# A change to a kernel

A Trainium2 kernel in Tile for eight cores. Each change is traced through the code before it is run; then its result is given, and at the end why.

## The inputs

From the reference program:

~~~python
kernel_name = 'mk_sandwich_d1_jaxref_r4_da72ca'
_drawn_inputs = setup_float32
def setup_float32(seed: int=0):
    np.random.seed(seed)
    _w = jnp.asarray
    def _L0_attn_setup():
        import jax, jax.numpy as jnp
        import numpy as np
        DIM = 256
        DIM_HEAD = 64
        HEADS = DIM // DIM_HEAD
        B, N = (2, 512)
        LN_EPS = 1e-05
        RMS_EPS = 1e-08
        def _rmsnorm(x, gamma):
            d = x.shape[-1]
            norm = jnp.linalg.norm(x, axis=-1, keepdims=True) * d ** (-0.5)
            return x / jnp.maximum(norm, RMS_EPS) * gamma
        def _layernorm(x, gamma, beta):
            mu = jnp.mean(x, axis=-1, keepdims=True)
            var = jnp.var(x, axis=-1, keepdims=True)
            return (x - mu) * jax.lax.rsqrt(var + LN_EPS) * gamma + beta
        key = jax.random.key(0)
        ks = jax.random.split(key, 8)
        s = DIM ** (-0.5)
        return {'x': jax.random.normal(ks[0], (B, N, DIM), dtype=jnp.float32), 'ln_gamma': jnp.ones((DIM,), jnp.float32), 'ln_beta': jnp.zeros((DIM,), jnp.float32), 'q_gamma': jnp.ones((DIM_HEAD,), jnp.float32), 'k_gamma': jnp.ones((DIM_HEAD,), jnp.float32), 'w_q': jax.random.normal(ks[1], (DIM, DIM), jnp.float32) * s, 'w_k': jax.random.normal(ks[2], (DIM, DIM), jnp.float32) * s, 'w_v': jax.random.normal(ks[3], (DIM, DIM), jnp.float32) * s, 'w_o': jax.random.normal(ks[4], (DIM, DIM), jnp.float32) * s, 'b_o': jnp.zeros((DIM,), jnp.float32)}
    _L0_attn_in = _L0_attn_setup()
    def _L0_ffn_setup():
        import jax, jax.numpy as jnp
        import numpy as np
        B, S, H, E = (2, 2048, 256, 8)
        SCALE = 0.5
        key = jax.random.key(0)
        k1, k2 = jax.random.split(key)
        x = jax.random.normal(k1, (B, S, H), dtype=jnp.float32)
        gate_w = jax.random.normal(k2, (E, H), dtype=jnp.float32) * 0.02
        coeff = SCALE * (1.0 + 0.05 * jnp.arange(E, dtype=jnp.float32))
        expert_w = coeff[:, None, None] * jnp.eye(H, dtype=jnp.float32)
        return {'x': x, 'gate_w': gate_w, 'expert_w': expert_w}
    _L0_ffn_in = _L0_ffn_setup()
    _d = {'L0_attn_x': _L0_attn_in['x'], 'L0_attn_ln_gamma': _L0_attn_in['ln_gamma'], 'L0_attn_ln_beta': _L0_attn_in['ln_beta'], 'L0_attn_q_gamma': _L0_attn_in['q_gamma'], 'L0_attn_k_gamma': _L0_attn_in['k_gamma'], 'L0_attn_w_q': _L0_attn_in['w_q'], 'L0_attn_w_k': _L0_attn_in['w_k'], 'L0_attn_w_v': _L0_attn_in['w_v'], 'L0_attn_w_o': _L0_attn_in['w_o'], 'L0_attn_b_o': _L0_attn_in['b_o'], 'L0_ffn_gate_w': _L0_ffn_in['gate_w'], 'L0_ffn_expert_w': _L0_ffn_in['expert_w']}
    _x0 = _d['L0_attn_x']
    _d['L0_attn_x'] = jax.random.normal(jax.random.fold_in(jax.random.key(0), 1), (2, 2048, 256), dtype=_x0.dtype)
    del _x0
    return _d
def setup_float32(seed=0):
    import zlib
    import numpy as np
    out = dict(_drawn_inputs(seed))
    spreads = {'L0_attn_ln_gamma': (1.0, 0.2),
     'L0_attn_ln_beta': (0.0, 0.1),
     'L0_attn_q_gamma': (1.0, 0.2),
     'L0_attn_k_gamma': (1.0, 0.2),
     'L0_attn_b_o': (0.0, 0.1)}
    factors = {}
    for name, (base, spread) in spreads.items():
        noise = np.random.default_rng([zlib.crc32(name.encode()), seed]).standard_normal(out[name].shape)
        drawn = base * np.exp(spread * noise) if base else spread * noise
        out[name] = jnp.asarray(drawn.astype(out[name].dtype))
    for name, factor in factors.items():
        out[name] = (out[name] * factor).astype(out[name].dtype)
    return out
def setup_inputs():
    return {k: jnp.asarray(v).astype(jnp.bfloat16) for k, v in setup_float32(0).items()}
~~~

## The kernel

This version passes the check below.

~~~python
import numpy as np
from concourse import mybir
import concourse.bass as bass
from concourse.libnrt import (
    PhysicalAddress,
    get_dma_mask_from_physical,
    logical_to_physical_core_id,
)
F32 = mybir.dt.float32
BF = mybir.dt.bfloat16
U32 = mybir.dt.uint32
AF = mybir.ActivationFunctionType
ALU = mybir.AluOpType
POOL = mybir.EngineType.Pool
SP = mybir.EngineType.SP
P = 128
EPS = 1e-5
NT = 4
NH = 4
DH = 64
VW = NH * (DH + 1)
NE = 8
def input_shard_spec():
    return {"L0_attn_x": ("core_a", ("core_b", "hbm"), None)}
def _engines(ps, pd, taken, want):
    free = get_dma_mask_from_physical(ps, pd) & ~taken
    mine = [e for e in range(16) if free >> e & 1][:want]
    assert len(mine) == want
    return sum(1 << e for e in mine)
def _constants():
    import ml_dtypes
    gsel = np.zeros((8, 4, P))
    for j in range(4):
        for hh in range(2):
            gsel[2 * j + hh, j, hh * 64:(hh + 1) * 64] = 1.0
    b = ml_dtypes.bfloat16
    return np.eye(P).astype(b), gsel.reshape(8, -1).astype(b)
def kernel(tc, ins, outs):
    nc = tc.nc
    x = ins["L0_attn_x"]
    out = outs[0]
    from contextlib import ExitStack
    with ExitStack() as es:
        sb = es.enter_context(tc.tile_pool(name="sb", bufs=1))
        wk = es.enter_context(tc.tile_pool(name="wk", bufs=2))
        ps = es.enter_context(tc.tile_pool(name="ps", bufs=1, space=bass.MemoryType.PSUM))
        KW = 2 * 256
        VC = 2 * VW
        def kvtile(name):
            return sb.tile([P, KW + VC], BF, name=name)
        def kview(t):
            return t[:, 0:KW].rearrange("p (m k) -> p m k", m=2)
        def vview(t):
            return t[:, KW:KW + VC].rearrange("p (t h d) -> p t h d", t=2, h=NH)
        own = [kvtile(f"own{c}") for c in range(2)]
        remote = [[kvtile(f"rem{c}{i}") for i in range(3)] for c in range(2)]
        G = [sb.tile([P, 8, 256], BF, name=f"G{i}") for i in range(NT)]
        x_sb = sb.tile([P, NT, 256], BF, name="x_sb")
        wqkv = sb.tile([P, 3, 2, 256], BF, name="wqkv")
        ident_t = sb.tile([P, P], BF, name="ident")
        ident = ident_t[:]
        gsel = sb.tile([P, 4, P], BF, name="gsel")
        sel = sb.tile([P, 4, P], BF, name="sel")
        e0_t = sb.tile([P, P], BF, name="e0")
        e0 = e0_t[:]
        iota = sb.tile([P, NE, P], BF, name="iota")
        gb = sb.tile([4, P], BF, name="gb")
        gbf = sb.tile([P, 4], F32, name="gbf")
        qkg = sb.tile([8, 2, DH], BF, name="qkg")
        wo = sb.tile([P, 2, 256], BF, name="wo")
        gw = sb.tile([P, 256], BF, name="gw")
        bo = sb.tile([P, 256], BF, name="bo")
        ew = sb.tile([P, NE, 2, 256], BF, name="ew")
        eps2 = sb.tile([P, 1], F32, name="eps2")
        eps1 = sb.tile([P, 1], F32, name="eps1")
        rn = sb.tile([P, 512], BF, name="rn")
        mhalf = sb.tile([P, 4], F32, name="mhalf")
        cen = sb.tile([P, 2, 256], BF, name="cen")
        xc = sb.tile([P, NT, 256], F32, name="xc")
        xv = x[0].rearrange("(t p) f -> p t f", p=P)
        id_np, gs_np = _constants()
        id_d = nc.inline_tensor(id_np, name="ident_tab")
        gs_d = nc.inline_tensor(gs_np, name="gsel_tab")
        def wview(n):
            return ins[n].rearrange("(o p) i -> p o i", p=P)
        nc.vector.memset(rn[:], 0.0)
        nc.scalar.preload_act_table_set("natural_log_exp_and_others")
        nc.vector.memset(gsel[:], 0.0)
        nc.vector.memset(eps2[:], EPS * EPS)
        nc.vector.memset(eps1[:], EPS)
        nc.vector.memset(gw[:], 0.0)
        nc.vector.memset(bo[:], 0.0)
        nc.sync.dma_start(out=x_sb[:, 0:2, :], in_=xv[:, 0:2, :])
        nc.scalar.dma_start(out=ident, in_=id_d[:, :])
        nc.sync.dma_start(out=wqkv[:, 0], in_=wview("L0_attn_w_q"))
        nc.scalar.dma_start(out=wqkv[:, 1], in_=wview("L0_attn_w_k"))
        nc.sync.dma_start(out=x_sb[:, 2:4, :], in_=xv[:, 2:4, :])
        nc.scalar.dma_start(out=gb[0:2, :], in_=ins["L0_attn_ln_gamma"].rearrange("(i p) -> i p", p=P))
        nc.scalar.dma_start(out=gb[2:4, :], in_=ins["L0_attn_ln_beta"].rearrange("(i p) -> i p", p=P))
        nc.sync.dma_start(out=wqkv[:, 2], in_=wview("L0_attn_w_v"))
        nc.sync.dma_start(out=gsel[0:8].rearrange("p j c -> p (j c)"), in_=gs_d[:, :])
        nc.sync.dma_start(out=qkg[:, 0, :], in_=ins["L0_attn_q_gamma"].rearrange("(o d) -> o d", o=1).to_broadcast([8, DH]))
        nc.sync.dma_start(out=qkg[:, 1, :], in_=ins["L0_attn_k_gamma"].rearrange("(o d) -> o d", o=1).to_broadcast([8, DH]))
        nc.sync.dma_start(out=wo[:], in_=wview("L0_attn_w_o"))
        nc.sync.dma_start(out=gw[0:8, :], in_=ins["L0_ffn_gate_w"][:, :])
        nc.sync.dma_start(out=bo[0:1, :], in_=ins["L0_attn_b_o"].rearrange("(o d) -> o d", o=1))
        ewv = ins["L0_ffn_expert_w"].rearrange("e (o p) h -> p e o h", p=P)
        nc.sync.dma_start(out=ew[:, 0:4], in_=ewv[:, 0:4])
        nc.sync.dma_start(out=ew[:, 4:8], in_=ewv[:, 4:8])
        cc = es.enter_context(tc.collective(
            replica_groups=[list(range(8))],
            shared_outs=[t[:] for t in remote[0] + remote[1] + G],
            sems=8 + 2 * NT))
        sem_kv, sem_kvs = [cc.sems[0:2], cc.sems[2:4]], [cc.sems[4:6], cc.sems[6:8]]
        sem_g, sem_gs = cc.sems[8:8 + NT], cc.sems[8 + NT:]
        es.enter_context(tc.manual_schedule(engines={
            mybir.EngineType.PE, mybir.EngineType.Activation, mybir.EngineType.DVE, POOL}))
        nc.gpsimd.memset(mhalf[:], -0.5)
        for e in range(NE):
            nc.gpsimd.memset(iota[:, e, :], float(e))
        nc.vector.memset(sel[:], 0.0)
        self_ = sel[:].rearrange("p j c -> p (j c)")
        for hh in range(2):
            nc.vector.memset(self_[hh * 64:(hh + 1) * 64, hh:512:130], 1.0)
        nc.vector.memset(e0, 0.0)
        nc.vector.memset(e0_t[0:1, :], 1.0)
        for t in own:
            nc.vector.memset(vview(t)[:, :, :, DH:DH + 1], 1.0)
        wu = ps.tile([P, 512], F32, name="wu", tag="m", bufs=3)
        def warm(n, tag):
            w_ = ps.tile([P, 512], F32, name="wu", tag=tag, bufs=3 if tag == "m" else 1)
            for _ in range(n):
                nc.tensor.matmul(w_[:], lhsT=ident, rhs=sel[:].rearrange("p j c -> p (j c)"), start=True, stop=True)
        for _ in range(9):
            nc.tensor.matmul(wu[:], lhsT=rn[:, 0:128], rhs=rn[:], start=True, stop=True)
        def mtile(dt=F32):
            n = 512 if dt == F32 else 1024
            return ps.tile([P, n], dt, name="m", tag="m", bufs=3)
        z = sb.tile([P, NT, 256], BF, name="z")
        xnT = sb.tile([P, 2, 512], BF, name="xnT")
        qT = sb.tile([P, 2, 512], BF, name="qT")
        wqkT = sb.tile([P, 2, 512], BF, name="wqkT")
        wvT = sb.tile([P, 2, 256], BF, name="wvT")
        mv = sb.tile([P, NT, 2], F32, name="mv")
        lv = sb.tile([P, NT], F32, name="lv")
        rs = sb.tile([P, NT], F32, name="rs")
        nc.vector.memset(cen[:], -1.0 / 256)
        def stats01(c):
            for t in (2 * c, 2 * c + 1):
                st = wk.tile([P, 6], F32, name="st")
                nc.vector.bn_stats(st[:], x_sb[:, t, :])
                nc.vector.bn_aggr(mv[:, t, :], st[:])
        def rstd0(c):
            s = slice(2 * c, 2 * c + 2)
            nc.scalar.activation(lv[:, s], mv[:, s, 1], AF.Ln, scale=1.0 + EPS, bias=eps2[:])
            nc.scalar.activation(rs[:, s], lv[:, s], AF.Exp, scale=-0.5)
        def zmul(c):
            for t in (2 * c, 2 * c + 1):
                nc.vector.tensor_scalar(z[:, t, :], x_sb[:, t, :], mv[:, t, 0:1], rs[:, t:t + 1],
                                        op0=ALU.subtract, op1=ALU.mult)
        def ztrans(c):
            tp = [mtile(BF) for _ in range(2)]
            for i in range(2):
                for d in range(2):
                    nc.tensor.transpose(tp[i][:, d * 128:(d + 1) * 128],
                                        z[:, 2 * c + d, i * 128:(i + 1) * 128], ident)
            return tp
        def chunk(c):
            return slice(c * 256, (c + 1) * 256)
        def proj1(c, w):
            o = ps.tile([P, 2, 256], F32, name="proj", tag="m" if w else "O", bufs=3 if w else 1)
            for j in range(2):
                for i in range(2):
                    nc.tensor.matmul(o[:, j, :], lhsT=wqkT[:, i, (2 * w + j) * 128:(2 * w + j + 1) * 128],
                                     rhs=xnT[:, i, chunk(c)], start=(i == 0), stop=(i == 1))
            return o
        def vproj(c):
            vv = mtile()
            for d in range(2):
                for i in range(2):
                    nc.tensor.matmul(vv[:, d * 256:(d + 1) * 256],
                                     lhsT=xnT[:, i, (2 * c + d) * 128:(2 * c + d + 1) * 128], rhs=wvT[:, i, :],
                                     start=(i == 0), stop=(i == 1))
            return vv
        def vevac(c, vv, eng):
            o = vview(own[c])[:, :, :, 0:DH]
            i_ = vv[:].rearrange("p (t h d) -> p t h d", t=2, h=NH)
            if eng == "act":
                nc.scalar.copy(o, i_)
            else:
                nc.vector.tensor_copy(o, i_)
        def selmm(sq):
            ss = mtile()
            for n, j in enumerate((2, 3, 0, 1)):
                nc.tensor.matmul(ss[:, 0:256], lhsT=sel[:, j, :], rhs=sq[:, j, :], start=(n == 0), stop=(n == 3))
            return ss
        def clamp(ss):
            sc = wk.tile([8, 256], F32, name="sc")
            nc.vector.tensor_scalar(sc[:], ss[0:8, 0:256], 64.0 * 1e-16, None, op0=ALU.max)
            return sc
        def rnorm(c, sc):
            ls = wk.tile([8, 256], F32, name="ls")
            nc.scalar.activation(ls[:], sc[:], AF.Ln)
            nc.scalar.activation(rn[0:8, chunk(c)], ls[:], AF.Exp, scale=-0.5)
        def gselmm(c):
            rep = ps.tile([P, 4, 256], F32, name="rep", tag="S", bufs=2)
            for j in (2, 3, 0, 1):
                nc.tensor.matmul(rep[:, j, :], lhsT=gsel[:, j, :], rhs=rn[:, chunk(c)], start=True, stop=True)
            return rep
        sqs, qks = {}, {}
        for c_ in range(2):
            sqs[c_] = wk.tile([P, 4, 256], BF, name="sq")
            qks[c_] = wk.tile([P, 4, 256], BF, name="qks")
        def square(c, w, o):
            nc.scalar.activation(sqs[c][:, 2 * w:2 * w + 2, :], o[:], AF.Square)
        def evac(c, w, o):
            nc.vector.tensor_copy(qks[c][:, 2 * w:2 * w + 2, :], o[:])
        def mults(c, qk, rep):
            nc.vector.tensor_tensor(kview(own[c]), qk[:, 2:4, :], rep[:, 2:4, :], op=ALU.mult)
            nc.vector.tensor_tensor(qT[:, :, chunk(c)], qk[:, 0:2, :], rep[:, 0:2, :], op=ALU.mult)
        def xnevac(c, tp):
            nc.scalar.activation(xnT[:, 0, chunk(c)], tp[0][:, 0:256], AF.Identity, scale=gbf[:, 0:1], bias=gbf[:, 2:3])
            nc.vector.tensor_scalar(xnT[:, 1, chunk(c)], tp[1][:, 0:256], gbf[:, 1:2], gbf[:, 3:4],
                                    op0=ALU.mult, op1=ALU.add)
        def wtrans(ws):
            pt = ps.tile([P, 2, 2, 128], BF, name="pt", tag="S" if ws < 2 else "O", bufs=2 if ws < 2 else 1)
            for i in range(2):
                for o in range(2):
                    nc.tensor.transpose(pt[:, i, o, :], wqkv[:, ws, o, i * 128:(i + 1) * 128], ident)
            return pt
        wT4 = wqkT[:].rearrange("p i (w c) -> p i w c", w=2)
        def fold(pt):
            return pt[:].rearrange("p i o k -> p i (o k)")
        for o in range(2):
            blk = cen[:, o, o * 128:(o + 1) * 128]
            nc.vector.tensor_tensor(blk, blk, ident, op=ALU.add)
        ptk, ptq = wtrans(1), wtrans(0)
        gbp = mtile(BF)
        nc.tensor.transpose(gbp[:, 0:4], gb[:], ident_t[0:4, 0:4])
        ptv = wtrans(2)
        stats01(0)
        rstd0(0)
        nc.scalar.copy(wT4[:, :, 1, :], fold(ptk))
        nc.vector.tensor_copy(gbf[:], gbp[:, 0:4])
        zmul(0)
        tp0 = ztrans(0)
        xnevac(0, tp0)
        warm(4, "m")
        nc.vector.tensor_copy(wT4[:, :, 0, :], fold(ptq))
        stats01(1)
        nc.scalar.copy(wvT[:], fold(ptv))
        k0 = proj1(0, 1)
        square(0, 1, k0)
        q0 = proj1(0, 0)
        square(0, 0, q0)
        gq8 = sb.tile([8, DH], F32, name="gq8")
        nc.gpsimd.tensor_tensor(gq8[:], qkg[:, 0, :], qkg[:, 1, :], op=ALU.mult)
        nc.gpsimd.tensor_scalar(gq8[:], gq8[:], 8.0, None, op0=ALU.mult)
        gsq = gsel[0:8, 0:2, :].rearrange("p j (h d) -> p (j h) d", h=2)
        nc.gpsimd.tensor_tensor(gsq, gsq, gq8[:].unsqueeze(1).to_broadcast([8, 4, DH]), op=ALU.mult)
        rstd0(1)
        evac(0, 1, k0)
        warm(2, "m")
        ss0 = selmm(sqs[0])
        evac(0, 0, q0)
        sc0 = clamp(ss0)
        vv0 = vproj(0)
        rnorm(0, sc0)
        zmul(1)
        tp1 = ztrans(1)
        xnevac(1, tp1)
        rep0 = gselmm(0)
        vevac(0, vv0, "act")
        mults(0, qks[0], rep0)
        k1 = proj1(1, 1)
        q1 = proj1(1, 0)
        square(1, 1, k1)
        square(1, 0, q1)
        evac(1, 1, k1)
        evac(1, 0, q1)
        def exchange(c):
            src, dst = own[c], remote[c]
            for arm in tc.SwitchCoreId([POOL], n=256):
                lg = arm.logical
                base4 = lg - lg % 4
                me = lg % 4
                ps_ = int(arm) % 128
                def transfer(d, taken, want, sem):
                    pd = logical_to_physical_core_id(base4 + (me ^ d), arm.node_id_4, trn_type="TRN2")
                    pa = PhysicalAddress.from_phys(pd)
                    return bass.RemoteDMATransfer(
                        dma_engine_mask=_engines(ps_, pd, taken, want), srcs=[src[:]],
                        dsts=[bass.Dst(dst[d - 1][:], rid=pa.rid, pnc=pa.pnc, write_sem=sem.sem)])
                cc.remote_dma_fused([transfer(1, 0, 16, sem_kv[c][0])], local_sem=sem_kvs[c][0])
                cc.remote_dma_fused([transfer(2, 0xff00, 8, sem_kv[c][1]), transfer(3, 0x00ff, 8, sem_kv[c][1])],
                                    local_sem=sem_kvs[c][1])
            cc.wait_inc(sem_kv[c][0], 16, acquire=[dst[0][:]])
            cc.wait_inc(sem_kv[c][1], 16, acquire=[d[:] for d in dst[1:]])
        loc = own
        rem = remote[0] + remote[1]
        own0, own1, (par0, *far0), (par1, *far1) = own[0], own[1], remote[0], remote[1]
        runs = [(0, [own0, par0]), (1, [own0, par0]), (0, [own1, par1] + far0), (1, [own1, par1]),
                (0, far1), (1, far0 + far1),
                (2, [own0, own1, par0, par1] + far0 + far1), (3, [own0, own1, par0, par1] + far0 + far1)]
        steps, seen = [], {}
        for t, chunks in runs:
            left = sum(len(c) for u, c in runs if u == t) - seen.get(t, 0) - len(chunks)
            for n, kv in enumerate(chunks):
                end = None
                if n == len(chunks) - 1:
                    end = "final" if left == 0 else "add" if t in seen else "park"
                steps.append((t, kv, n == 0, end, t in seen))
            seen[t] = seen.get(t, 0) + len(chunks)
        oloc = [sb.tile([P, NH, DH + 1], F32, name=f"oloc{t}") for t in range(NT)]
        NS = len(steps)
        Sb, PPb, Ob = {}, {}, [None]
        def qk_mm(n):
            t, pair = steps[n][0:2]
            S = ps.tile([P, 2, 2, 2, 128], F32, name="S", tag="S", bufs=2)
            kt = kview(pair)
            for j in range(2):
                for m in range(2):
                    for r in range(2):
                        rows = slice(r * 64, (r + 1) * 64)
                        nc.tensor.matmul(S[:, r, j, m, :], lhsT=kt[rows, m, j * 128:(j + 1) * 128],
                                         rhs=qT[rows, m, t * 128:(t + 1) * 128], start=True, stop=True)
            Sb[n] = S
        def expo(n):
            pp = wk.tile([P, 2, 2, 2, 128], BF, name="pp", bufs=4)
            nc.scalar.activation(pp[:], Sb.pop(n)[:], AF.Exp)
            PPb[n] = pp
        def pv_mm(n):
            t, pair, first, end, parked = steps[n]
            pp = PPb.pop(n)
            if first:
                Ob[0] = ps.tile([P, 512], F32, name="O", tag="O")
            O = Ob[0]
            vt = vview(pair)
            for j in range(2):
                for h in range(NH):
                    nc.tensor.matmul(O[:, h * 65:(h + 1) * 65], lhsT=pp[:, h % 2, j, h // 2, :],
                                     rhs=vt[:, j, h, :], start=(first and j == 0 and h == 0),
                                     stop=(end is not None and j == 1 and h == 3), skip_group_check=True)
            Ov = O[:, 0:VW].rearrange("p (h d) -> p h d", h=NH)
            if end == "park":
                nc.vector.tensor_copy(oloc[t][:], Ov)
            elif end == "add":
                nc.vector.tensor_tensor(oloc[t][:], oloc[t][:], Ov, op=ALU.add)
            elif end == "final":
                g = ffn(t, O, oloc[t] if parked else None)
                bg.append([next(g) + 1, g, t])
        woT = sb.tile([P, 2, 256], BF, name="woT")
        ewT = sb.tile([P, NE, 2, 256], BF, name="ewT")
        gwT = sb.tile([P, 2, 8], BF, name="gwT")
        def prep():
            st = wk.tile([1, 6], F32, name="bst")
            nc.vector.bn_stats(st[:], bo[0:1, :])
            bmv = wk.tile([1, 2], F32, name="bmv")
            nc.vector.bn_aggr(bmv[:], st[:])
            nc.vector.tensor_scalar(bo[0:1, :], bo[0:1, :], bmv[:, 0:1], None, op0=ALU.subtract)
            tp = mtile(BF)
            for i in range(2):
                nc.tensor.transpose(tp[:, i * 128:(i + 1) * 128], gw[:, i * 128:(i + 1) * 128], ident)
            nc.vector.tensor_copy(gwT[:], tp[:, 0:256].rearrange("p (i k) -> p i k", i=2)[:, :, 0:8])
            yield 1
            tp = mtile()
            for i in range(2):
                for o in range(2):
                    nc.tensor.matmul(tp[:, i * 256:(i + 1) * 256], lhsT=wo[:, o, i * 128:(i + 1) * 128], rhs=cen[:, o, :],
                                     start=(o == 0), stop=(o == 1))
            nc.vector.tensor_copy(woT[:], tp[:].rearrange("p (i k) -> p i k", i=2))
            yield 1
            for e in range(0, NE, 2):
                tp = mtile(BF)
                for d in range(2):
                    for i in range(2):
                        for o in range(2):
                            c = (d * 4 + i * 2 + o) * 128
                            nc.tensor.transpose(tp[:, c:c + 128], ew[:, e + d, o, i * 128:(i + 1) * 128], ident)
                for d in range(2):
                    nc.vector.tensor_copy(ewT[:, e + d], tp[:, d * 512:(d + 1) * 512].rearrange("p (i k) -> p i k", i=2))
                yield 1
        done = [False]
        gaps = [[2, 1, 1, 1, 1, 0, 2, 0, 1, 1, 1, 1, 1, 0, 2],
                [2, 1, 1, 1, 1, 0, 1, 0, 1, 99] + [9] * 5,
                [2, 1, 1, 1, 1, 0, 99] + [9] * 8,
                [9] * 15]
        def ffn(t, oa, ol):
            gap = iter(gaps[t])
            def cp(o, i):
                if done[0]:
                    nc.scalar.copy(o, i)
                else:
                    nc.vector.tensor_copy(o, i)
            def rstd(src, eps, name):
                r = wk.tile([P, 1], F32, name=name + "r")
                if done[0]:
                    junk = wk.tile([P, 256], BF, name="junk")
                    ss_ = wk.tile([P, 1], F32, name=name + "q")
                    nc.scalar.activation(junk[:], src, AF.Square, accum_out=ss_[:])
                    l = wk.tile([P, 1], F32, name=name + "l")
                    nc.scalar.activation(l[:], ss_[:], AF.Ln, scale=1.0 / 256, bias=eps1[:] if eps is None else eps)
                    nc.scalar.activation(r[:], l[:], AF.Exp, scale=-0.5)
                    return r
                st = wk.tile([P, 6], F32, name=name + "s")
                nc.vector.bn_stats(st[:], src)
                mv_ = wk.tile([P, 2], F32, name=name + "m")
                nc.vector.bn_aggr(mv_[:], st[:])
                v = wk.tile([P, 1], F32, name=name + "v")
                nc.vector.tensor_scalar(v[:], mv_[:, 1:2], EPS if eps is None else eps, None, op0=ALU.add)
                nc.gpsimd.tensor_tensor(r[:], v[:], mhalf[:, 0:1], op=ALU.pow)
                return r
            t2 = wk.tile([P, NH, DH + 1], F32, name="t2")
            oav = oa[:, 0:VW].rearrange("p (h d) -> p h d", h=NH)
            if ol is None:
                nc.vector.tensor_copy(t2[:], oav)
            else:
                nc.vector.tensor_tensor(t2[:], oav, ol[:], op=ALU.add)
            rec = wk.tile([P, NH, 1], F32, name="rec")
            nc.vector.reciprocal(rec[:], t2[:, :, DH:DH + 1])
            on = wk.tile([P, NH, DH], BF, name="on")
            nc.vector.tensor_tensor(on[:], t2[:, :, 0:DH], rec[:].to_broadcast([P, NH, DH]), op=ALU.mult)
            yield next(gap)
            tp = mtile(BF)
            onf = on[:].rearrange("p h d -> p (h d)")
            for i in range(2):
                nc.tensor.transpose(tp[:, i * 128:(i + 1) * 128], onf[:, i * 128:(i + 1) * 128], ident)
            oT = wk.tile([P, 2, 128], BF, name="oT")
            cp(oT[:], tp[:, 0:256].rearrange("p (i k) -> p i k", i=2))
            yield next(gap)
            y = mtile()
            nc.tensor.matmul(y[:, 0:256], lhsT=e0, rhs=bo[:], start=True, stop=False)
            for i in range(2):
                nc.tensor.matmul(y[:, 0:256], lhsT=oT[:, i, :], rhs=woT[:, i, :], start=False, stop=(i == 1))
            r1 = rstd(y[:, 0:256], None, "ya")
            yield next(gap)
            x2 = wk.tile([P, 256], BF, name="x2", bufs=4)
            nc.vector.scalar_tensor_tensor(x2[:], y[:, 0:256], r1[:], xc[:, t, :], op0=ALU.mult, op1=ALU.add)
            yield next(gap)
            tp = mtile(BF)
            for i in range(2):
                nc.tensor.transpose(tp[:, i * 128:(i + 1) * 128], x2[:, i * 128:(i + 1) * 128], ident)
            x2T = wk.tile([P, 2, 128], BF, name="x2T", bufs=3)
            cp(x2T[:], tp[:, 0:256].rearrange("p (i k) -> p i k", i=2))
            yield next(gap)
            sc = mtile()
            for i in range(2):
                nc.tensor.matmul(sc[:, 0:8], lhsT=x2T[:, i, :], rhs=gwT[:, i, :], start=(i == 0), stop=(i == 1))
            m8 = wk.tile([P, 8], F32, name="m8")
            nc.vector.max(m8[:], sc[:, 0:8])
            i8 = wk.tile([P, 8], U32, name="i8")
            nc.vector.max_index(i8[:], m8[:], sc[:, 0:8])
            ix = wk.tile([P, 1], BF, name="ix")
            nc.vector.tensor_copy(ix[:], i8[:, 0:1])
            yield next(gap)
            st = wk.tile([P, 6], F32, name="zs")
            nc.vector.bn_stats(st[:], x2[:])
            mv2 = wk.tile([P, 2], F32, name="zm")
            nc.vector.bn_aggr(mv2[:], st[:])
            we = wk.tile([P, 1], F32, name="we", bufs=4)
            nc.vector.tensor_scalar(we[:], mv2[:, 1:2], EPS, EPS, op0=ALU.add, op1=ALU.mult)
            yield next(gap)
            rp = mtile()
            nc.tensor.matmul(rp[:, 0:128], lhsT=ix[:].to_broadcast([P, P]), rhs=ident, start=True, stop=True)
            ir = wk.tile([P, 1, 128], BF, name="ir")
            cp(ir[:, 0, :], rp[:, 0:128])
            yield next(gap)
            oh = wk.tile([P, NE, 1, 128], BF, name="oh", bufs=3)
            mx = wk.tile([P, 2, NE, 128], BF, name="mx", bufs=3)
            for q in range(2):
                es_ = slice(q * 4, (q + 1) * 4)
                nc.vector.tensor_tensor(oh[:, es_, 0, :], ir[:].to_broadcast([P, 4, 128]), iota[:, es_, :], op=ALU.is_equal)
                for i in range(2):
                    eng = nc.gpsimd if i == 1 and q == 1 and not done[0] else nc.vector
                    eng.tensor_tensor(mx[:, i, es_, :], oh[:, es_, 0, :],
                                      x2T[:, i:i + 1, :].to_broadcast([P, 4, 128]), op=ALU.mult)
                yield next(gap)
            tag = (None, "O", "S", "S")[t]
            y = ps.tile([P, 512], F32, name="yt", tag=tag, bufs=2 if tag == "S" else 1) if done[0] else mtile()
            for i in range(2):
                nc.tensor.matmul(y[:, i * 128:(i + 1) * 128], lhsT=x2T[:, i, :], rhs=ident, start=(i == 0), stop=False,
                                 skip_group_check=True)
            for e in range(NE):
                for i in range(2):
                    nc.tensor.matmul(y[:, 0:256], lhsT=mx[:, i, e, :], rhs=ewT[:, e, i, :], start=False,
                                     stop=(e == NE - 1 and i == 1), skip_group_check=True)
                if e % 2 == 1 and e < NE - 1:
                    yield next(gap)
            yield next(gap)
            st = wk.tile([P, 6], F32, name="was")
            nc.vector.bn_stats(st[:], y[:, 0:256])
            mv3 = wk.tile([P, 2], F32, name="wam")
            nc.vector.bn_aggr(mv3[:], st[:])
            r3 = wk.tile([P, 1], F32, name="war")
            a = wk.tile([P, 256], F32, name="a", bufs=3)
            if done[0]:
                l = wk.tile([P, 1], F32, name="wal")
                nc.scalar.activation(l[:], mv3[:, 1:2], AF.Ln, bias=we[:])
                nc.scalar.activation(r3[:], l[:], AF.Exp, scale=-0.5)
                nc.gpsimd.tensor_scalar(a[:], x2[:], mv[:, t, 0:1], None, op0=ALU.add)
                u = wk.tile([P, 256], F32, name="u", bufs=3)
                if t == NT - 1:
                    nc.vector.tensor_scalar(u[:], y[:, 0:256], mv3[:, 0:1], None, op0=ALU.subtract)
                    yield next(gap)
                    nc.vector.scalar_tensor_tensor(G[t][:, 0, :], u[:], r3[:], a[:], op0=ALU.mult, op1=ALU.add)
                else:
                    nm = wk.tile([P, 1], F32, name="nm")
                    nc.vector.tensor_scalar(nm[:], mv3[:, 0:1], r3[:], -1.0, op0=ALU.mult, op1=ALU.mult)
                    nc.scalar.activation(u[:], y[:, 0:256], AF.Identity, scale=r3[:], bias=nm[:])
                    yield next(gap)
                    nc.vector.tensor_tensor(G[t][:, 0, :], u[:], a[:], op=ALU.add)
            else:
                v = wk.tile([P, 1], F32, name="wav")
                nc.vector.tensor_scalar(v[:], mv3[:, 1:2], we[:], None, op0=ALU.add)
                nc.gpsimd.tensor_tensor(r3[:], v[:], mhalf[:, 0:1], op=ALU.pow)
                mr = wk.tile([P, 1], F32, name="mr")
                nc.gpsimd.tensor_tensor(mr[:], mv3[:, 0:1], r3[:], op=ALU.mult)
                nc.gpsimd.tensor_tensor(mr[:], mv[:, t, 0:1], mr[:], op=ALU.subtract)
                yield next(gap)
                nc.vector.tensor_scalar(a[:], x2[:], mr[:], None, op0=ALU.add)
                nc.vector.scalar_tensor_tensor(G[t][:, 0, :], y[:, 0:256], r3[:], a[:], op0=ALU.mult, op1=ALU.add)
        def send(t):
            ov = out[:, :, :].flatten_outer_dims().rearrange("(r t p) f -> t p r f", r=8, t=NT)
            final = t == NT - 1
            if final:
                for c_ in range(2):
                    for d_ in range(2):
                        cc.wait_inc(sem_kvs[c_][d_], 16, acquire_for_writing=[own[c_][:]], block_collective=True)
            for arm in tc.SwitchCoreId([POOL, SP], n=256):
                lg = arm.logical
                me = lg % 8
                if me == 0:
                    cc.wait_inc(sem_g[t], 16 + 6 * 8, acquire=[G[t][:]])
                    nc.sync.dma_start(out=ov[t], in_=G[t][:])
                else:
                    pd = logical_to_physical_core_id(lg - me, arm.node_id_4, trn_type="TRN2")
                    ps_ = int(arm) % 128
                    pa = PhysicalAddress.from_phys(pd)
                    nq = 16 if me == 1 else 8
                    cc.remote_dma_fused([bass.RemoteDMATransfer(
                        dma_engine_mask=_engines(ps_, pd, 0, nq), srcs=[G[t][:, 0, :]],
                        dsts=[bass.Dst(G[t][:, me, :], rid=pa.rid, pnc=pa.pnc, write_sem=sem_g[t].sem)])],
                        local_sem=sem_gs[t])
                    if final:
                        for t_ in range(NT):
                            cc.wait_inc(sem_gs[t_], nq, acquire_for_writing=[G[t_][:, 0, :]], block_collective=True)
        bg = []
        def pump():
            for it in list(bg):
                it[0] -= 1
                while it[0] == 0:
                    it[0] = next(it[1], None)
                if it[0] is None:
                    bg.remove(it)
                    if it[2] is not None:
                        send(it[2])
        exchange(0)
        qk_mm(0)
        expo(0)
        ss1 = selmm(sqs[1])
        sc1 = clamp(ss1)
        vv1 = vproj(1)
        qk_mm(1)
        rnorm(1, sc1)
        expo(1)
        rep1 = gselmm(1)
        mults(1, qks[1], rep1)
        vevac(1, vv1, "dve")
        exchange(1)
        for t in range(NT):
            nc.gpsimd.tensor_scalar(xc[:, t, :], x_sb[:, t, :], mv[:, t, 0:1], None, op0=ALU.subtract)
        pv_mm(0)
        bg.append([1, prep(), None])
        for n in range(2, NS):
            if n == 2:
                qk_mm(2)
            expo(n)
            if n + 1 < NS:
                qk_mm(n + 1)
            pv_mm(n - 1)
            pump()
        done[0] = True
        pv_mm(NS - 1)
        left = {it[2]: it[1] for it in bg}
        for t in (2, 1, 2, 3, 3, 1, 2, 1, 3, 3, 1, 3, 2, 1, 3, 2, 3, 2, 3, 3, 2, 3, 1, 3, 3, 3, 2, 2, 3, 3):
            if next(left[t], None) is None:
                send(t)
~~~

## The check

Each version is built for the chip and then run in the instruction-level simulator with its race detector on. The run must end, and the outputs must be finite and agree with the reference within bounds. A version can fail by a data race, a semaphore race, a deadlock, NaN or inf, wrong values, a read of memory that it has not written, or a refusal by the build. The simulator fills memory that was never written with NaN and refuses most reads of bytes that still belong to an earlier tile. Tile gives a tile its slot at its first write; tiles of one tag take their slots in the order in which the code first writes them, while other ready work may be reordered; a deadlock over slots is found when the kernel is built.

## Change 1, to the kernel above

~~~diff
--- before.py
+++ after.py
@@ -20,6 +20,7 @@
 DH = 64
 VW = NH * (DH + 1)
 NE = 8
+SMAX = 60.0
 def input_shard_spec():
     return {"L0_attn_x": ("core_a", ("core_b", "hbm"), None)}
 def _engines(ps, pd, taken, want):
@@ -55,6 +56,7 @@
         own = [kvtile(f"own{c}") for c in range(2)]
         remote = [[kvtile(f"rem{c}{i}") for i in range(3)] for c in range(2)]
         G = [sb.tile([P, 8, 256], BF, name=f"G{i}") for i in range(NT)]
+        G2 = sb.tile([P, 8, NT, 256], BF, name="G2")
         x_sb = sb.tile([P, NT, 256], BF, name="x_sb")
         wqkv = sb.tile([P, 3, 2, 256], BF, name="wqkv")
         ident_t = sb.tile([P, P], BF, name="ident")
@@ -109,10 +111,11 @@
         nc.sync.dma_start(out=ew[:, 4:8], in_=ewv[:, 4:8])
         cc = es.enter_context(tc.collective(
             replica_groups=[list(range(8))],
-            shared_outs=[t[:] for t in remote[0] + remote[1] + G],
-            sems=8 + 2 * NT))
+            shared_outs=[t[:] for t in remote[0] + remote[1] + G + [G2]],
+            sems=10 + 2 * NT))
         sem_kv, sem_kvs = [cc.sems[0:2], cc.sems[2:4]], [cc.sems[4:6], cc.sems[6:8]]
-        sem_g, sem_gs = cc.sems[8:8 + NT], cc.sems[8 + NT:]
+        sem_g, sem_gs = cc.sems[8:8 + NT], cc.sems[8 + NT:8 + 2 * NT]
+        sem_g2, sem_gs2 = cc.sems[8 + 2 * NT:]
         es.enter_context(tc.manual_schedule(engines={
             mybir.EngineType.PE, mybir.EngineType.Activation, mybir.EngineType.DVE, POOL}))
         nc.gpsimd.memset(mhalf[:], -0.5)
@@ -361,6 +364,7 @@
             tp = mtile(BF)
             for i in range(2):
                 nc.tensor.transpose(tp[:, i * 128:(i + 1) * 128], gw[:, i * 128:(i + 1) * 128], ident)
+            bound()
             nc.vector.tensor_copy(gwT[:], tp[:, 0:256].rearrange("p (i k) -> p i k", i=2)[:, :, 0:8])
             yield 1
             tp = mtile()
@@ -380,12 +384,20 @@
                 for d in range(2):
                     nc.vector.tensor_copy(ewT[:, e + d], tp[:, d * 512:(d + 1) * 512].rearrange("p (i k) -> p i k", i=2))
                 yield 1
+        g2_ = sb.tile([8, DH], F32, name="gg2")
+        gm8 = sb.tile([8, 8], F32, name="gm8")
+        safe_t = sb.tile([8, 1], mybir.dt.int32, name="safe")
+        def bound():
+            nc.vector.tensor_tensor(g2_[:], gq8[:], gq8[:], op=ALU.mult)
+            nc.vector.max(gm8[:], g2_[:])
+            nc.vector.tensor_scalar(safe_t[:], gm8[:, 0:1], SMAX * SMAX, None, op0=ALU.is_le)
         done = [False]
         gaps = [[2, 1, 1, 1, 1, 0, 2, 0, 1, 1, 1, 1, 1, 0, 2],
                 [2, 1, 1, 1, 1, 0, 1, 0, 1, 99] + [9] * 5,
                 [2, 1, 1, 1, 1, 0, 99] + [9] * 8,
                 [9] * 15]
-        def ffn(t, oa, ol):
+        def ffn(t, oa, ol, dst=None):
+            dst = G[t][:, 0, :] if dst is None else dst
             gap = iter(gaps[t])
             def cp(o, i):
                 if done[0]:
@@ -476,7 +488,7 @@
                                       x2T[:, i:i + 1, :].to_broadcast([P, 4, 128]), op=ALU.mult)
                 yield next(gap)
             tag = (None, "O", "S", "S")[t]
-            y = ps.tile([P, 512], F32, name="yt", tag=tag, bufs=2 if tag == "S" else 1) if done[0] else mtile()
+            y = ps.tile([P, 512], F32, name="yt", tag=tag, bufs=2 if tag == "S" else 1) if done[0] and tag else mtile()
             for i in range(2):
                 nc.tensor.matmul(y[:, i * 128:(i + 1) * 128], lhsT=x2T[:, i, :], rhs=ident, start=(i == 0), stop=False,
                                  skip_group_check=True)
@@ -502,13 +514,13 @@
                 if t == NT - 1:
                     nc.vector.tensor_scalar(u[:], y[:, 0:256], mv3[:, 0:1], None, op0=ALU.subtract)
                     yield next(gap)
-                    nc.vector.scalar_tensor_tensor(G[t][:, 0, :], u[:], r3[:], a[:], op0=ALU.mult, op1=ALU.add)
+                    nc.vector.scalar_tensor_tensor(dst, u[:], r3[:], a[:], op0=ALU.mult, op1=ALU.add)
                 else:
                     nm = wk.tile([P, 1], F32, name="nm")
                     nc.vector.tensor_scalar(nm[:], mv3[:, 0:1], r3[:], -1.0, op0=ALU.mult, op1=ALU.mult)
                     nc.scalar.activation(u[:], y[:, 0:256], AF.Identity, scale=r3[:], bias=nm[:])
                     yield next(gap)
-                    nc.vector.tensor_tensor(G[t][:, 0, :], u[:], a[:], op=ALU.add)
+                    nc.vector.tensor_tensor(dst, u[:], a[:], op=ALU.add)
             else:
                 v = wk.tile([P, 1], F32, name="wav")
                 nc.vector.tensor_scalar(v[:], mv3[:, 1:2], we[:], None, op0=ALU.add)
@@ -518,7 +530,7 @@
                 nc.gpsimd.tensor_tensor(mr[:], mv[:, t, 0:1], mr[:], op=ALU.subtract)
                 yield next(gap)
                 nc.vector.tensor_scalar(a[:], x2[:], mr[:], None, op0=ALU.add)
-                nc.vector.scalar_tensor_tensor(G[t][:, 0, :], y[:, 0:256], r3[:], a[:], op0=ALU.mult, op1=ALU.add)
+                nc.vector.scalar_tensor_tensor(dst, y[:, 0:256], r3[:], a[:], op0=ALU.mult, op1=ALU.add)
         def send(t):
             ov = out[:, :, :].flatten_outer_dims().rearrange("(r t p) f -> t p r f", r=8, t=NT)
             final = t == NT - 1
@@ -581,7 +593,63 @@
             pump()
         done[0] = True
         pv_mm(NS - 1)
+        safe = nc.values_load(safe_t[0:1, 0:1], min_val=0, max_val=1)
         left = {it[2]: it[1] for it in bg}
         for t in (2, 1, 2, 3, 3, 1, 2, 1, 3, 3, 1, 3, 2, 1, 3, 2, 3, 2, 3, 3, 2, 3, 1, 3, 3, 3, 2, 2, 3, 3):
             if next(left[t], None) is None:
                 send(t)
+        def exact(t):
+            kvs = own + rem
+            O = ps.tile([P, 512], F32, name="O", tag="O")
+            def scores(n, rows, m):
+                S = mtile()
+                for d in range(2):
+                    nc.tensor.matmul(S[:, d * 256:(d + 1) * 256], lhsT=qT[rows, m, t * 128:(t + 1) * 128],
+                                     rhs=kview(kvs[n + d])[rows, m, :], start=True, stop=True)
+                return S
+            for h in range(NH):
+                rows, m = slice(h % 2 * 64, h % 2 * 64 + 64), h // 2
+                xm = wk.tile([P, 4], F32, name="xm")
+                for n in range(0, 8, 2):
+                    S = scores(n, rows, m)
+                    nc.vector.tensor_reduce(xm[:, n // 2:n // 2 + 1], S[:], axis=mybir.AxisListType.X, op=ALU.max)
+                nb = wk.tile([P, 1], F32, name="nb")
+                nc.vector.tensor_reduce(nb[:], xm[:], axis=mybir.AxisListType.X, op=ALU.max)
+                nc.vector.tensor_scalar(nb[:], nb[:], -1.0, None, op0=ALU.mult)
+                for n in range(0, 8, 2):
+                    S = scores(n, rows, m)
+                    pr = wk.tile([P, 512], BF, name="pr")
+                    nc.scalar.activation(pr[:], S[:], AF.Exp, bias=nb[:])
+                    tp = mtile(BF)
+                    for j in range(4):
+                        nc.tensor.transpose(tp[:, j * 128:(j + 1) * 128], pr[:, j * 128:(j + 1) * 128], ident)
+                    pT = wk.tile([P, 4, 128], BF, name="pT")
+                    nc.vector.tensor_copy(pT[:], tp[:, 0:512].rearrange("p (j q) -> p j q", j=4))
+                    for j in range(4):
+                        nc.tensor.matmul(O[:, h * 65:(h + 1) * 65], lhsT=pT[:, j, :],
+                                         rhs=vview(kvs[n + j // 2])[:, j % 2, h, :],
+                                         start=(h == 0 and n == 0 and j == 0), stop=(h == NH - 1 and n == 6 and j == 3),
+                                         skip_group_check=True)
+            for _ in ffn(t, O, None, G2[:, 0, t, :]):
+                pass
+        with tc.If(safe < 1):
+            for t in range(NT):
+                exact(t)
+            ov = out[:, :, :].flatten_outer_dims().rearrange("(r t p) f -> t p r f", r=8, t=NT)
+            for arm in tc.SwitchCoreId([POOL, SP], n=256):
+                lg = arm.logical
+                me = lg % 8
+                if me == 0:
+                    cc.wait_inc(sem_g2, 16 + 6 * 8, acquire=[G2[:]])
+                    for t in range(NT):
+                        nc.sync.dma_start(out=ov[t], in_=G2[:, :, t, :])
+                else:
+                    pd = logical_to_physical_core_id(lg - me, arm.node_id_4, trn_type="TRN2")
+                    ps_ = int(arm) % 128
+                    pa = PhysicalAddress.from_phys(pd)
+                    nq = 16 if me == 1 else 8
+                    cc.remote_dma_fused([bass.RemoteDMATransfer(
+                        dma_engine_mask=_engines(ps_, pd, 0, nq), srcs=[G2[:, 0]],
+                        dsts=[bass.Dst(G2[:, me], rid=pa.rid, pnc=pa.pnc, write_sem=sem_g2.sem)])],
+                        local_sem=sem_gs2)
+                    cc.wait_inc(sem_gs2, nq, acquire_for_writing=[G2[:, 0]], block_collective=True)
~~~

### Trace

1. The hunks, in order.
 - `SMAX = 60.0`: a constant.
 - `G2`: SBUF `[P, 8, NT, 256]` bf16, 16 KiB per partition.
 - `tc.collective`: `G2` joins `shared_outs`; sems go from 16 to 18; `sem_gs` gains an end bound; `sem_g2, sem_gs2` are new.
 - `prep`: a call of `bound()` between the `gw` transposes and the `gwT` copy.
 - New tiles `g2_`, `gm8`, `safe_t`, and `bound` itself, three DVE operations.
 - `ffn`: a `dst` argument replaces `G[t][:, 0, :]` at three writes; the `yt` choice gains `and tag`.
 - `values_load` of `safe_t` after the last `pv_mm`.
 - `exact(t)`, tags "O" and "m", new `wk` tiles `xm`, `nb`, `pr`, `pT`.
 - `tc.If(safe < 1)` with `exact`, a remote send of `G2` and output DMAs.

2. Semaphore slices. NT is 4, so `sems` is 18. `sem_g` is 8:12, `sem_gs` is 12:16, and `cc.sems[16:]` has two entries, which unpack into two names. No old entry shifts. `sem_g2` is touched only by the new sends and the new wait, so no old increment can meet the new wait. The indices close.

3. Space. The k/v tiles take 8 × 2064 = 16.5 KB, `G` 16 KiB, `G2` 16 KiB, `ew` and `ewT` 8 KiB each, the remaining `sb` tiles about 35 KiB. The large `wk` tags are `mx` 12 KiB, `oh` 6, `pp` 8, `sq` and `qks` 8, `a` and `u` 6, new `pr` and `pT` 4. The total is around 150 KiB against about 208 KiB usable, per the Trainium skill's SBUF page. PSUM has "m" 3 banks, "O" 1, "S" 2 × 2 banks: 8, with no new tag. Space closes.

4. Is `bound` defined, and is `gq8` written, before use? `prep` is a generator; its body first runs in `pump()`, after `def bound` and the three tile calls. `gq8` is written by `nc.gpsimd.tensor_tensor(gq8[:], qkg[:, 0, :], qkg[:, 1, :], ...)` and multiplied by 8, long before in the code. `g2_` is `[8, 64]`, written whole; `nc.vector.max(gm8[:], g2_[:])` fills all eight columns; `tensor_scalar(safe_t[:], gm8[:, 0:1], 3600, op0=ALU.is_le)` writes `[8, 1]` int32. All are SBUF operands at partition 0 on DVE. The Vector page warns that a same-engine read after write without a semaphore is stale; these are tile accesses, for which the waits are generated from tracked dependencies. This closes.

5. Does the extra DVE work between the transposes and the `gwT` copy block a slot? It holds the "m" tile somewhat longer. `bound` waits only for `gq8`, which Pool issues before `exchange(0)`, so Pool owes nothing to later PE work. Pool's earlier wait would be for `qkg` and `gsel` loads on SP. No cycle forms.

6. Which branch is taken? `q_gamma` and `k_gamma` are exp(0.2 · normal), 64 draws each. The product has log spread about 0.28; a three-sigma product is about 2.3, times 8 about 19. Reaching 60 needs a product of 7.5, log 2.0, about seven sigma. So gm8 is some hundreds, below 3600, and `safe` is 1. A value of 1 satisfies `min_val=0, max_val=1`. `qkg` broadcasts one row to 8 partitions and gammas are not in `input_shard_spec`, so every core reads the same value from `safe_t[0:1, 0:1]` and takes the same branch. The body must therefore build but is skipped.

7. Is the load ordered behind the write? `values_load` comes after `pv_mm(NS - 1)` in code; `bound` ran in `prep`'s first step at an early pump. The tile read carries a dependency on DVE's write, already issued, so each engine meets a satisfied producer. The tail does not depend on `safe`. No wait loops back.

8. `ffn` on the main path. `dst` defaults to `G[t][:, 0, :]`, the same address as before. `done[0] and tag`: for t = 1, 2, 3 with `done` true the tag is "O", "S", "S", as before; with `done` false, `mtile()`, as before. For t = 0 the tail order contains no 0, so only `exact(0)` meets the None tag, and it gets `mtile()`. The results stay.

9. Does the body deadlock over slots at build? `exact(0)` first writes `O` in "O", whose last holder, t = 1's `yt`, was read in the tail. First pass over h = 0: four `S` tiles in three "m" slots, each read by one `tensor_reduce` issued directly after it. Second pass: `S`, read by the Exp; then `tp`, read by the `pT` copy; then four matmuls into `O`. At most two "m" tiles are needed at once. The last trip, h = 3, n = 6, j = 3, sets stop. Then `ffn` copies `O` to `t2` before its other PSUM tiles. For t = 1, `yt` takes "O" after that copy; for t = 2 and 3, "S". No tile waits for a reader issued behind it.

10. Operand legality in the body. `scores`: lhsT `qT[rows, m, ...]` and rhs `kview(...)[rows, m, :]` both start at partition 0 or 64; 256 fp32 columns twice fill one 2 KiB bank. Each group is a single start/stop matmul, so the second's clearing of bits loses nothing; the PSUM page says only bits, not data, are cleared. `O` uses start only on the first matmul, columns 0:260, same quadrants. Transposes go bf16 to a bf16 tile of 2 KiB, contiguous even runs. Exp reads PSUM and writes SBUF with a `[P, 1]` bias; reductions have one PSUM input. Pool in the `done` branch handles SBUF only. Legal.

11. Sending in the body: `G2[:, 0]` is `[P, 4, 256]` and matches `G2[:, me]`. Core 0 waits 16 + 6 × 8 = 64: the partner posts 16, six others 8 each, as the masks give. `ov[t]` is `[p, 8, f]` and `G2[:, :, t, :]` matches. The main path neither writes nor reads `G2`, so no unwritten byte is read. `own` is acquired for writing in `send(3)`, but `exact` only reads it.

12. Could the skipped collective commands leave a wait unmet? The increments and waits on `sem_g2` and `sem_gs2` both sit under the same `If`, and all cores choose alike. How the builder accounts for remote sends inside a conditional is not printed; nothing in the lines shows a refusal.

13. Weighing: the main path gains three DVE operations and a register load, with values unchanged. The riskiest new access is the register load of `safe_t`, closed by `bound()` being called in `prep`'s first step before it; the residual risk is the builder's handling of the conditional with collective sends. The forecast is a pass.

Verdict before the run: it passes the check (chance of passing: 69 in 100).

### Result

The version deadlocked.

~~~text
concourse.bass_interp.DeadlockException: Deadlock detected!
Tile G2_115 (needed by I-160, InstRemoteDMABroadcastHostgenTriggerAnt from kernel.py::112) is waiting for a slot of tag 'G2' (without tag= or offset=, a tile's tag is its name) of pool 'sb' (bufs=1); all of that tag's slots are held by G2_113.
If the tiles on a line above must be live at the same time, raise bufs= for their tag or give some of them another tag.
Core 0, ins I-335, BassTileSwitchBlock from kernel.py::286 deadlocked waiting for instruction I-160, InstRemoteDMABroadcastHostgenTriggerAnt from kernel.py::112 to start in instruction I-335
Core 0, ins I-848, InstRemoteWaitInc from kernel.py::300 deadlocked waiting for instruction I-160, InstRemoteDMABroadcastHostgenTriggerAnt from kernel.py::112 to complete in instruction I-848
Core 0, ins I-848, InstRemoteWaitInc from kernel.py::300 deadlocked waiting for instruction I-595, InstRemoteDMAHostgenTriggerAnt from kernel.py::298 to start in instruction I-848
Core 0, ins I-848, InstRemoteWaitInc from kernel.py::300 deadlocked waiting for instruction I-721, InstRemoteDMAHostgenTriggerAnt from kernel.py::298 to start in instruction I-848
Core 0, ins I-848, InstRemoteWaitInc from kernel.py::300 deadlocked waiting for instruction I-369, InstRemoteDMAHostgenTriggerAnt from kernels/tile_own_562b9625
~~~

## Trying a fix

The message says that G2_115, needed by I-160 at line 112, the tc.collective call, waits for the only slot of tag 'G2' in pool 'sb', held by G2_113. A tile without `tag=` or `offset=` takes its name as tag. The list G names its tiles f"G{i}", so G[2] is already "G2"; the change adds a fourth-rank tile with name="G2" right after G3, which fits the numbers 113 and 115. Both are in shared_outs, so I-160 needs both at once, while G[2] is released only after send(2), whose remote DMA comes after I-160. The exchange switch at 286 and the wait at 300 are stuck behind that; the last line is cut. The new tile's name set it off. A repair has to give it a slot of its own: a unique name suffices, while bufs=2 would oversize G[2]. The other new names repeat none in their pools.

~~~diff
--- before.py
+++ after.py
@@ -57,5 +57,5 @@
         remote = [[kvtile(f"rem{c}{i}") for i in range(3)] for c in range(2)]
         G = [sb.tile([P, 8, 256], BF, name=f"G{i}") for i in range(NT)]
-        G2 = sb.tile([P, 8, NT, 256], BF, name="G2")
+        G2 = sb.tile([P, 8, NT, 256], BF, name="gexact")
         x_sb = sb.tile([P, NT, 256], BF, name="x_sb")
         wqkv = sb.tile([P, 3, 2, 256], BF, name="wqkv")
~~~

With its own tag the new tile takes 16 KiB and G[2] goes back to 4 KiB, so the collective's ready signal finds both slots free; the total of about 150 KiB stays well under 208 KiB. The main path keeps its values. The early deadlock may have hidden a fault in the register load or in collective sends inside tc.If, where 64 counts are announced on core 0 in a skipped body. Nothing printed shows one, so a pass is more likely. Chance of passing: 70 in 100.

The patched version passed the check.

The run confirms that the new name ends the deadlock; the patched version was not run on a chip. The patch cures the fault, adds no order and gives up no part of the change. With these inputs `safe` is 1, so the body of `tc.If(safe < 1)` passed the build but its numbers were not tested.

## Why change 1 failed

The deciding rule is in the message's own text: without `tag=` or `offset=`, a tile's tag is its name, whatever Python variable holds it. `sb` has `bufs=1`, so two tiles that share a name there cannot be live together, and `shared_outs` requires exactly that. Before the change `f"G{i}"` made the only tile of that name, so every shared buffer had a slot of its own.

On a chip. The build stops while the instructions are being ordered, so no program exists and nothing reaches a chip.

The trace in hindsight. The forecast was wrong. Step 1 listed `G2` with its shape, but no step compared its name with the existing ones. Step 3 counted "`G` 16 KiB, `G2` 16 KiB", assuming separate slots. That step asked about new tags for PSUM and counted the new `wk` tags `pr` and `pT`, but did not ask which tag `G2` takes in `sb`. Step 9 tested slots of "O", "m" and "S" in the conditional body and left pool `sb` out. Expanding `name=f"G{i}"` for `i = 2` shows the collision before any run.

Step 11 says that core 0 "waits"; `cc.wait_inc` without `block_collective` only declares the count, which holds this core's later reads and writes of `G2`. The same step says that the main path neither writes nor reads `G2`; it overlooks that `tc.collective`, called outside the `If`, needs a slot for every tile in `shared_outs`. Step 13 ranked the register load of `safe_t` as the riskiest access, while the collision lay in the allocation line. Step 12 left the sends inside the `If` open; the patched version passes the check with them unchanged.

To carry over. When a change adds a tile to a pool, expand every formatted name in that pool, such as `f"G{i}"`, and compare it and every given tag with the new tile's, because the name of a tile without `tag=` or `offset=` is its tag. No more tiles of one tag can be live at once than its `bufs`; with `bufs=1`, that is one.
